# A change to a kernel

A Trainium2 kernel in raw Bass. Each change is traced through the code before it is run; then its result is given, and at the end why.

## The inputs

From the reference program:

~~~python
kernel_name = 'mk_gnn_resnorm_d1_gnn_r32_bd027d'
_drawn_inputs = setup_inputs
def setup_inputs(seed: int=0):
    np.random.seed(seed)
    _w = jnp.asarray
    def _rec_inputs():
        import jax
        import jax.numpy as jnp
        _gk = jax.random.key(seed)
        x = -0.000202 + 1 * jax.random.normal(jax.random.fold_in(_gk, 1), (50000, 128), jnp.float32)
        _s = jax.random.randint(jax.random.fold_in(_gk, 2), (12500,), 0, 50000, jnp.int32)
        _d = jax.random.randint(jax.random.fold_in(_gk, 3), (12500,), 0, 50000, jnp.int32)
        _loop = jnp.arange(50000, dtype=jnp.int32)
        src = jnp.concatenate([_s, _d, _loop])
        dst = jnp.concatenate([_d, _s, _loop])
        _o = jnp.argsort(dst, stable=True)
        src = src[_o]
        dst = dst[_o]
        return (x, src, dst)
    x, src, dst = _rec_inputs()
    def _L0_gnn_setup():
        import jax, jax.numpy as jnp
        import numpy as np
        NUM_LAYERS = 4
        HIDDEN = 128
        N_NODES = 50000
        N_EDGES = 25000
        def _gru_cell(inp, h, w_ih, w_hh, b_ih, b_hh):
            gi = inp @ w_ih.T + b_ih
            gh = h @ w_hh.T + b_hh
            i_r, i_z, i_n = jnp.split(gi, 3, axis=-1)
            h_r, h_z, h_n = jnp.split(gh, 3, axis=-1)
            r = jax.nn.sigmoid(i_r + h_r)
            z = jax.nn.sigmoid(i_z + h_z)
            n = jnp.tanh(i_n + r * h_n)
            return (1.0 - z) * n + z * h
        key = jax.random.key(seed)
        ks = jax.random.split(key, 8)
        s = 1.0 / np.sqrt(HIDDEN)
        node_embed = jax.random.normal(ks[0], (N_NODES, HIDDEN), dtype=jnp.float32)
        edge_index = jax.random.randint(ks[1], (2, N_EDGES), 0, N_NODES, dtype=jnp.int64)
        weight = jax.random.normal(ks[2], (NUM_LAYERS, HIDDEN, HIDDEN), dtype=jnp.float32) * s
        w_ih = jax.random.normal(ks[3], (3 * HIDDEN, HIDDEN), dtype=jnp.float32) * s
        w_hh = jax.random.normal(ks[4], (3 * HIDDEN, HIDDEN), dtype=jnp.float32) * s
        b_ih = jax.random.normal(ks[5], (3 * HIDDEN,), dtype=jnp.float32) * s
        b_hh = jax.random.normal(ks[6], (3 * HIDDEN,), dtype=jnp.float32) * s
        return {'node_embed': node_embed, 'edge_index': edge_index, 'weight': weight, 'w_ih': w_ih, 'w_hh': w_hh, 'b_ih': b_ih, 'b_hh': b_hh}
    _L0_gnn_all = _L0_gnn_setup()
    _L0_gnn_in = {k: v for k, v in _L0_gnn_all.items() if k in ('weight', 'w_ih', 'w_hh', 'b_ih', 'b_hh')}
    del _L0_gnn_all
    return {'x': x, 'src': src, 'dst': dst, 'L0_gnn_weight': _L0_gnn_in['weight'], 'L0_gnn_w_ih': _L0_gnn_in['w_ih'], 'L0_gnn_w_hh': _L0_gnn_in['w_hh'], 'L0_gnn_b_ih': _L0_gnn_in['b_ih'], 'L0_gnn_b_hh': _L0_gnn_in['b_hh']}
def setup_inputs(seed=0):
    import zlib
    import numpy as np
    out = dict(_drawn_inputs(seed))
    spreads = {}
    factors = {}
    for name, (base, spread) in spreads.items():
        noise = np.random.default_rng([zlib.crc32(name.encode()), seed]).standard_normal(out[name].shape)
        drawn = base * np.exp(spread * noise) if base else spread * noise
        out[name] = jnp.asarray(drawn.astype(out[name].dtype))
    for name, factor in factors.items():
        out[name] = (out[name] * factor).astype(out[name].dtype)
    return out
~~~

## The kernel

This version passes the check below. Parts that the changes do not touch are left out, as marked.

~~~python
from contextlib import ExitStack
import concourse.bass as bass
from concourse import mybir
F32 = mybir.dt.float32
F32R = mybir.dt.float32r
I32 = mybir.dt.int32
ALU = mybir.AluOpType
ACT = mybir.ActivationFunctionType
P = 128
D = 128
ROWS = 80
RPP = 5
BLK = ROWS * RPP
TILES = 2
CAP = TILES * P
RING = 5
CHUNK = 120
WCH = 7
WIN = CHUNK * WCH
EPS = 1e-5
V_DIAG = 2
V_ROWS = 10
V_BIAS = 11
V_WEIGHTS = V_BIAS + 1
V_SLOTS = V_WEIGHTS + 9 + 2 * (CAP // 8) - 1 + 3
V_TABLES = V_SLOTS + 1
V_CHECKS = V_TABLES + 3
V_FLAG = V_CHECKS + 1
def build(nc, x, src, dst, weight, w_ih, w_hh, b_ih, b_hh, out):
    N = x.shape[0]
    E = src.shape[0]
    L = weight.shape[0]
    NB = N // BLK
    GROUPS = NB // RING
    EP = NB
    EC = E // EP
    CPR = EC // CHUNK
    NCH = E // CHUNK
    assert NB * BLK == N and GROUPS * RING == NB and EP * EC == E and CPR * CHUNK == EC and NB <= P
    edge_sum = nc.dram_tensor("edge_sum", [N, D], F32, kind="Internal").ap()
    states = [x] + [nc.dram_tensor(f"state_{l}", [N, D], F32, kind="Internal").ap() for l in range(1, L)]
    def rows_of(t, b):
        v = t.rearrange("(b p k) f -> b p (k f)", p=ROWS, k=RPP)
        return v[bass.ds(b, 1), :, :].rearrange("b p m -> (b p) m")
    ctx = ExitStack()
    with ctx:
        def sb(name, shape, dt=F32):
            return ctx.enter_context(nc.sbuf_tensor(name, shape, dt))
        def ps(name, cols):
            return ctx.enter_context(nc.psum_tensor(name, [P, cols], F32))
        def sem(name):
            return ctx.enter_context(nc.semaphore(name))
# ... lines 53 to 90 left out
        before = sb("before", [CHUNK, CHUNK])
# ... lines 92 to 104 left out
        gath = sb("gath", [P, RING, TILES, D])
        g_hi = sb("g_hi", [P, RING, TILES, D], F32R)
# ... lines 107 to 125 left out
        x_rows = sb("x_rows", [ROWS, RING, RPP * D])
# ... lines 127 to 152 left out
        s_xld = [sem(f"x_rows_loaded_{u}") for u in range(RING)]
        s_gath = [sem(f"edges_gathered_{u}") for u in range(RING)]
        s_store = [sem(f"rows_stored_{u}") for u in range(RING)]
        s_pH = sem("h_transposed")
        s_hT = sem("h_copied")
        s_hhi = sem("h_high_parts")
        s_hlo = sem("h_low_parts")
        s_ghi = sem("gathered_high_parts")
        s_glo = sem("gathered_low_parts")
        s_ahi = sem("agg_high_parts")
        s_alo = sem("agg_low_parts")
        s_sel = sem("selection_built")
        s_pA = sem("edges_summed")
        s_agg = sem("agg_made")
        s_R = sem("r_product")
# ... lines 168 to 198 left out
        block = ctx.enter_context(nc.Block())
        def blocks(eng, step):
            for u in range(RING):
                step(0, u, u == 0, False)
            with eng.Fori(1, GROUPS - 1) as i:
                for u in range(RING):
                    step(i, u, False, False)
            for u in range(RING):
                step(GROUPS - 1, u, False, u == RING - 1)
        def after(i, u, k=1):
            i, u = i + (u + k) // RING, (u + k) % RING
            return RING * i + u, u, i
        def exists(i, u, k):
            return not isinstance(i, int) or RING * i + u + k < NB
        def one_by_one(eng, step):
            step(0, True)
            with eng.Fori(1, NB) as b:
                step(b, False)
        @block.sync
        def _(sp):
            sp.dma_start(dst_i[0:EP, :], dst.rearrange("(p j) -> p j", p=EP)).then_inc(s_edges, 16)
            sp.dma_start(src_i[0:EP, :], src.rearrange("(p j) -> p j", p=EP)).then_inc(s_edges, 16)
            sp.wait_ge(s_const, 1)
            sp.dma_start(nxt_i[0:EP - 1, :],
                         dst[1:1 + (EP - 1) * EC].rearrange("(p j) -> p j", j=EC)).then_inc(s_edges, 16)
            sp.dma_start(nxt_i[EP - 1:EP, 0:EC - 1],
                         dst[1 + (EP - 1) * EC:E].rearrange("(p j) -> p j", p=1)).then_inc(s_edges, 16)
            sp.dma_start(w_in[:, :, :], weight.rearrange("l i o -> i l o")).then_inc(s_w, 16)
            sp.dma_start(wih_in[:, :, :], w_ih.rearrange("(c o) k -> o c k", c=3)).then_inc(s_w, 16)
            sp.dma_start(whh_in[:, :, :], w_hh.rearrange("(c o) k -> o c k", c=3)).then_inc(s_w, 16)
            sp.dma_start(bih[:, :], b_ih.rearrange("(c o) -> o c", c=3), allow_slow_non_contiguous=True).then_inc(s_w, 16)
            sp.dma_start(bhh[:, :], b_hh.rearrange("(c o) -> o c", c=3), allow_slow_non_contiguous=True).then_inc(s_w, 16)
            def load(l, b, u):
                sp.dma_start(h_rows[:, u, :], rows_of(states[l], b)).then_inc(s_load[u], 16)
                if l == L - 1:
                    sp.dma_start(x_rows[:, u, :], rows_of(x, b)).then_inc(s_xld[u], 16)
            def store(l, b, u):
                sp.wait_ge(s_o, l * NB + b + 1)
                to = out if l == L - 1 else states[l + 1]
                sp.dma_start(rows_of(to, b), o_rows[:, u, :]).then_inc(s_store[u], 16)
            def fast_path():
                for l in range(L):
                    if l:
                        for u in range(RING):
                            sp.wait_ge(s_store[u], 16 * GROUPS * l)
                        sp.wait_ge(s_pH, l * NB)
                    for u in range(RING):
                        load(l, u, u)
                    with sp.Fori(0, GROUPS - 1) as i:
                        for u in range(RING):
                            b = RING * i + u
                            store(l, b, u)
                            load(l, b + RING, u)
                    for u in range(RING):
                        store(l, NB - RING + u, u)
                for u in range(RING):
                    sp.wait_ge(s_store[u], 16 * GROUPS * L)
            def general_path():
                for l in range(L):
                    if l:
                        sp.wait_ge(s_store[0], 16 * NB * l)
                    with sp.Fori(0, NB) as b:
                        sp.dma_start(rows_of(edge_sum, b), zeros[:, :]).then_inc(s_sum0, 16)
                    sp.wait_ge(s_sum0, 16 * NB * (l + 1))
                    def edge_row(r, first):
                        if not (first and l == 0):
                            sp.wait_ge(s_esc, 16 * (l * NCH + r))
                            sp.nop(nofuse=True)
                        for arr, to in ((src, e_src), (dst, e_dst)):
                            rows = arr.rearrange("(r j o) -> r j o", j=CHUNK, o=1)
                            sp.dma_start(to[:, :], rows[bass.ds(r, 1), :, :].rearrange("r j o -> (r j) o")).then_inc(s_eld[l], 16)
                    edge_row(0, True)
                    with sp.Fori(1, NCH) as r:
                        edge_row(r, False)
                    sp.wait_ge(s_esc, 16 * NCH * (l + 1))
                    def one(b, first):
                        if not (first and l == 0):
                            sp.wait_ge(s_store[0], 16 * (l * NB + b))
                            sp.nop(nofuse=True)
                        load(l, b, 0)
                        sp.dma_start(y_rows[:, 1, :], rows_of(edge_sum, b)).then_inc(s_agld, 16)
                        store(l, b, 0)
                    one_by_one(sp, one)
                sp.wait_ge(s_store[0], 16 * NB * L)
            sp.wait_ge(s_v, V_FLAG)
            flag = sp.value_load(flag_i[0:1, 0:1])
            with sp.If(flag == 0):
                fast_path()
            with sp.Else():
                general_path()
        @block.gpsimd
        def _(pool):
            nc.gpsimd.memset(nxt_i[:, :], N).then_inc(s_const, 1)
            nc.gpsimd.memset(ones[:, :], 1.0).then_inc(s_const, 1)
            nc.gpsimd.memset(ident[:, :], 0.0).then_inc(s_zero, 1)
            nc.gpsimd.iota(node_of_col[:, :], [[1, RPP], [RPP, ROWS]], base=0, channel_multiplier=0,
                           allow_small_or_imprecise_dtypes=True).then_inc(s_const, 1)
            nc.gpsimd.iota(blk_start[:, :], [[0, 1]], base=0, channel_multiplier=BLK,
                           allow_small_or_imprecise_dtypes=True).then_inc(s_const, 1)
            pool.wait_ge(s_zero, 1)
            nc.gpsimd.affine_select(out=ident[:, :], in_=ident[:, :], compare_op=ALU.not_equal, fill=1.0, base=0,
                                    pattern=[[-1, P]], channel_multiplier=1).then_inc(s_const, 1)
            nc.gpsimd.memset(win_dst[:, :], -1).then_inc(s_zero, 1)
            nc.gpsimd.memset(win_src[:, :], 0).then_inc(s_zero, 1)
            nc.gpsimd.memset(gath[:, :, :, :], 0.0).then_inc(s_zero, 1)
            nc.gpsimd.memset(mhalf[:, :], -0.5).then_inc(s_zero, 1)
            nc.gpsimd.memset(zeros[:, :], 0.0).then_inc(s_zero, 1)
            nc.gpsimd.memset(before[:, :], 1.0).then_inc(s_zero, 1)
            pool.wait_ge(s_zero, 7)
            nc.gpsimd.affine_select(out=before[:, :], in_=before[:, :], compare_op=ALU.is_gt, fill=0.0, base=0,
                                    pattern=[[-1, CHUNK]], channel_multiplier=1).then_inc(s_zero, 1)
            pool.wait_ge(s_v, V_ROWS)
# ... lines 311 to 317 left out
            last_node = pool.to_reg(N - 1)
            def split_h(l, b, u):
                pool.wait_ge(s_hhi, l * NB + b + 1)
                nc.gpsimd.tensor_tensor(h_lo[:, u, :], hT[:, u, :], h_hi[:, u, :].bitcast(F32),
                                        ALU.subtract).then_inc(s_hlo, 1)
            def root(l, b, u):
                pool.wait_ge(s_eps, b + 1)
                nc.gpsimd.tensor_tensor(rstd[:, u, :], veps[:, u, :], mhalf[:, :], ALU.pow).then_inc(s_rstd, 1)
            def fast_path():
                for l in range(L):
                    if l:
                        for u in range(RING):
                            pool.wait_ge(s_store[u], 16 * GROUPS * l)
                    def gather(b, u, used):
                        g = l * NB + b
                        if used:
                            pool.wait_ge(s_glo, g - RING + 1)
                            pool.nop(nofuse=True)
                        nc.gpsimd.tensor_copy(idx[:, :, u:u + 1], edge_src[:, :, bass.ds(b, 1)]).then_inc(s_idx, 1)
                        pool.wait_ge(s_idx, g + 1)
                        pool.nop(nofuse=True)
                        for j in range(TILES):
                            pool.indirect_dma_start(
                                out=gath[:, u, j, :], out_offset=None, in_=states[l],
                                in_offset=bass.IndirectOffsetOnAxis(ap=idx[:, j, u:u + 1], axis=0),
                                bounds_check=last_node, oob_is_err=False).then_inc(s_gath[u], 16)
                    def split_gathered(b, u, gathers, used):
                        g = l * NB + b
                        if used:
                            pool.wait_ge(s_pA, g - RING + 1)
                        pool.wait_ge(s_gath[u], 16 * TILES * gathers)
                        pool.nop(nofuse=True)
                        nc.gpsimd.tensor_copy(g_hi[:, u, :, :], gath[:, u, :, :]).then_inc(s_ghi, 1)
                        pool.wait_ge(s_ghi, g + 1)
                        nc.gpsimd.tensor_tensor(g_lo[:, u, :, :], gath[:, u, :, :], g_hi[:, u, :, :].bitcast(F32),
                                                ALU.subtract).then_inc(s_glo, 1)
                    def step(i, u, first, last):
                        if first:
                            for v in range(RING - 1):
                                gather(v, v, l > 0)
                            split_h(l, 0, 0)
                            split_gathered(0, 0, GROUPS * l + 1, l > 0)
                            split_h(l, 1, 1)
                        if exists(i, u, RING - 1):
                            nb, nu, ni = after(i, u, RING - 1)
                            gather(nb, nu, l > 0 or not isinstance(ni, int) or ni > 0)
                        if not last:
                            nb, nu, ni = after(i, u)
                            split_gathered(nb, nu, GROUPS * l + ni + 1, l > 0 or not isinstance(ni, int) or ni > 0)
                        if exists(i, u, 2):
                            split_h(l, *after(i, u, 2)[:2])
                        if l == L - 1:
                            if not first:
                                root(l, *after(i, u, -1)[:2])
                            if last:
                                root(l, RING * i + u, u)
                    blocks(pool, step)
            def general_path():
                for l in range(L):
                    def edge_row(r, first):
                        k = l * NCH + r
                        pool.wait_ge(s_eld[l], 2 * 16 * (r + 1))
                        pool.nop(nofuse=True)
                        for frm, at, to in ((states[l], e_src, e_rows), (edge_sum, e_dst, e_old)):
                            pool.indirect_dma_start(out=to[:, :], out_offset=None, in_=frm,
                                                    in_offset=bass.IndirectOffsetOnAxis(ap=at[:, :], axis=0),
                                                    bounds_check=last_node, oob_is_err=False).then_inc(s_ego[l], 16)
                        pool.wait_ge(s_ev, 5 * (k + 1))
                        pool.nop(nofuse=True)
                        pool.indirect_dma_start(out=edge_sum, in_=e_new[:, :], in_offset=None,
                                                out_offset=bass.IndirectOffsetOnAxis(ap=e_at[:, :], axis=0),
                                                bounds_check=last_node, oob_is_err=False).then_inc(s_esc, 16)
                    edge_row(0, True)
                    with pool.Fori(1, NCH) as r:
                        edge_row(r, False)
                    def one(b, first):
                        split_h(l, b, 0)
                        if l == L - 1:
                            root(l, b, 0)
                    one_by_one(pool, one)
            pool.wait_ge(s_v, V_FLAG)
            flag = pool.value_load(flag_i[0:1, 0:1])
            with pool.If(flag == 0):
                fast_path()
            with pool.Else():
                general_path()
        @block.tensor
        def _(pe):
# ... lines 406 to 415 left out
            for l, bank in enumerate((pZ, pHN, pIN, pH)):
                nc.tensor.matmul(bank[:, 0:3 * D], wT[:, l, :], wihT[:, :], start=True, stop=True).then_inc(s_wf, 1)
            pe.wait_ge(s_v, V_DIAG)
            for m in range(CPR):
                c = m * P
                last = nc.tensor.matmul(pO[0:NB, c:c + EP], ones[0:EP, 0:NB], diag[0:EP, m, 0:EP], start=True, stop=True)
            last.then_inc(s_bc, 1)
            pe.wait_ge(s_v, V_SLOTS)
            for j in range(TILES):
                nc.tensor.transpose(pA[:, j * NB:(j + 1) * NB], slot_dl[0:NB, j * P:(j + 1) * P], ident[0:NB, 0:NB])
            for j in range(TILES):
                last = nc.tensor.transpose(pA[:, (TILES + j) * NB:(TILES + j + 1) * NB],
                                           slot_src[0:NB, j * P:(j + 1) * P], ident[0:NB, 0:NB])
            last.then_inc(s_tab, 1)
            pe.wait_ge(s_v, V_CHECKS)
            pe.wait_ge(s_wfc, L)
            nc.tensor.matmul(pR[0:1, 0:1], checks[0:NB, :], ones[0:NB, 0:1], start=True, stop=True).then_inc(s_flag, 1)
            def at_least(s, value, start):
                if not start:
                    pe.wait_ge(s, value)
            def turn_h(l, b, u, loads, start):
                g = l * NB + b
                pe.wait_ge(s_load[u], 16 * loads)
                at_least(s_hhi, g, start)
                for k in range(RPP):
                    last = nc.tensor.transpose(pH[:, k * ROWS:(k + 1) * ROWS], h_rows[:, u, k * D:(k + 1) * D],
                                               ident[0:ROWS, 0:ROWS])
                last.then_inc(s_pH, 1)
            def sum_edges(l, b, u, start):
                g = l * NB + b
                pe.wait_ge(s_glo, g + 1)
                pe.wait_ge(s_sel, g + 1)
                at_least(s_agg, g, start)
                passes = [(part, j) for j in range(TILES) for part in (g_hi, g_lo)]
                for k, (part, j) in enumerate(passes):
                    last = nc.tensor.matmul(pA[:, 0:BLK], part[:, u, j, :], sel[:, u, j, :],
                                            start=k == 0, stop=k == len(passes) - 1)
                last.then_inc(s_pA, 1)
            def gates(l, b, u, start):
                g = l * NB + b
                pe.wait_ge(s_hlo, g + 1)
                pe.wait_ge(s_alo, g + 1)
                def product(bank, c, sides):
                    passes = []
                    for side in sides:
                        x_hi, x_lo, w_hi, w_lo = {
                            "in": (a_hi, a_lo, wf_hi[:, l, c * D:(c + 1) * D], wf_lo[:, l, c * D:(c + 1) * D]),
                            "state": (h_hi, h_lo, whh_hi[:, c * D:(c + 1) * D], whh_lo[:, c * D:(c + 1) * D])}[side]
                        passes += [(w_hi, x_hi), (w_hi, x_lo), (w_lo, x_hi)]
                    for k, (w, xx) in enumerate(passes):
                        last = nc.tensor.matmul(bank[:, 0:BLK], w, xx[:, u, :], start=k == 0, stop=k == len(passes) - 1)
                    return last
                at_least(s_r, g, start)
                product(pR, 0, ("in", "state")).then_inc(s_R, 1)
                at_least(s_t1, g, start)
                product(pHN, 2, ("state",)).then_inc(s_HN, 1)
                at_least(s_t2, g, start)
                product(pIN, 2, ("in",)).then_inc(s_IN, 1)
                at_least(s_z, g, start)
                product(pZ, 1, ("in", "state")).then_inc(s_Z, 1)
# ... lines 476 to 489 left out
            def fast_path():
                for l in range(L):
                    def step(i, u, first, last):
                        start = first and l == 0
                        if first:
                            turn_h(l, 0, 0, GROUPS * l + 1, start)
                            sum_edges(l, 0, 0, start)
                            turn_h(l, 1, 1, GROUPS * l + 1, False)
                        if exists(i, u, 2):
                            nb, nu, ni = after(i, u, 2)
                            turn_h(l, nb, nu, GROUPS * l + ni + 1, False)
                        if not last:
                            sum_edges(l, *after(i, u)[:2], False)
                        gates(l, RING * i + u, u, start)
                        if not first:
                            pb, pu, _ = after(i, u, -1)
                            turn_back(l, pb, pu, isinstance(i, int) and pb == 0)
                        if last:
                            turn_back(l, RING * i + u, u, False)
                    blocks(pe, step)
            def general_path():
                for l in range(L):
                    def edge_row(r, first):
                        k = l * NCH + r
                        pe.wait_ge(s_ediag, k + 1)
                        nc.tensor.matmul(pZ[0:CHUNK, 0:CHUNK], ones[0:CHUNK, 0:CHUNK], e_diag[:, :],
                                         start=True, stop=True).then_inc(s_ebc, 1)
                        pe.wait_ge(s_ev, 5 * k + 2)
                        pe.wait_ge(s_ego[l], 2 * 16 * (r + 1))
                        nc.tensor.matmul(pHN[0:CHUNK, 0:D], e_same[:, :], e_rows[:, :],
                                         start=True, stop=True).then_inc(s_esum, 1)
                    edge_row(0, True)
                    with pe.Fori(1, NCH) as r:
                        edge_row(r, False)
                    def one(b, first):
                        start = first and l == 0
                        turn_h(l, b, 0, l * NB + b + 1, start)
                        pe.wait_ge(s_agld, 16 * (l * NB + b + 1))
                        at_least(s_agg, l * NB + b, start)
                        for k in range(RPP):
                            last = nc.tensor.transpose(pA[:, k * ROWS:(k + 1) * ROWS], y_rows[:, 1, k * D:(k + 1) * D],
                                                       ident[0:ROWS, 0:ROWS])
                        last.then_inc(s_pA, 1)
                        gates(l, b, 0, start)
                        turn_back(l, b, 0, first)
                    one_by_one(pe, one)
            pe.wait_ge(s_v, V_FLAG)
            flag = pe.value_load(flag_i[0:1, 0:1])
            with pe.If(flag == 0):
                fast_path()
            with pe.Else():
                general_path()
        @block.scalar
        def _(act):
            act.wait_ge(s_wt, 1)
            nc.scalar.copy(wT[:, :, :].rearrange("p l d -> p (l d)"), pH[:, 0:L * D]).then_inc(s_wtc, 1)
            nc.scalar.copy(wihT[:, :], pA[:, 0:3 * D]).then_inc(s_wtc, 1)
            nc.scalar.copy(whh_hi[:, :], pR[:, 0:3 * D]).then_inc(s_wtc, 1)
            for l, bank in enumerate((pZ, pHN, pIN, pH)):
                act.wait_ge(s_wf, l + 1)
                nc.scalar.copy(wf_hi[:, l, :], bank[:, 0:3 * D]).then_inc(s_wfc, 1)
            def copy_h(l, b, u):
                act.wait_ge(s_pH, l * NB + b + 1)
                nc.scalar.copy(hT[:, u, :], pH[:, 0:BLK]).then_inc(s_hT, 1)
                nc.scalar.copy(h_hi[:, u, :], pH[:, 0:BLK]).then_inc(s_hhi, 1)
            def high_part(l, b, u):
                act.wait_ge(s_agg, l * NB + b + 1)
                nc.scalar.copy(a_hi[:, u, :], aggT[:, u, :]).then_inc(s_ahi, 1)
            def gates(l, b, u):
                g = l * NB + b
                act.wait_ge(s_R, g + 1)
                nc.scalar.activation(rg[:, :], pR[:, 0:BLK], ACT.Sigmoid, bias=bsum[:, 0:1]).then_inc(s_r, 1)
                act.wait_ge(s_t2, g + 1)
                nc.scalar.activation(ng[:, :], t2[:, :], ACT.Tanh, bias=bih[:, 2:3]).then_inc(s_n, 1)
                act.wait_ge(s_Z, g + 1)
                nc.scalar.activation(zg[:, :], pZ[:, 0:BLK], ACT.Sigmoid, bias=bsum[:, 1:2]).then_inc(s_z, 1)
            def rows_out(l, b, u, stored):
                g = l * NB + b
                if stored is not None:
                    act.wait_ge(s_store[u], 16 * stored)
                if l < L - 1:
                    act.wait_ge(s_pO, g + 1)
                    nc.scalar.copy(o_rows[:, u, :], pO[0:ROWS, 0:RPP * D]).then_inc(s_o, 1)
                else:
                    act.wait_ge(s_nmr, b + 1)
                    for k in range(RPP):
                        last = nc.scalar.activation(o_rows[:, u, k * D:(k + 1) * D], y_rows[:, u, k * D:(k + 1) * D],
                                                    ACT.Identity, bias=nmr[:, u, k:k + 1], scale=rstd[:, u, k:k + 1])
                    last.then_inc(s_o, 1)
            def fast_path():
                for l in range(L):
                    def earlier(i):
                        return None if l == 0 and isinstance(i, int) and i == 0 else GROUPS * l + i
                    def step(i, u, first, last):
                        if first:
                            copy_h(l, 0, 0)
                            high_part(l, 0, 0)
                            copy_h(l, 1, 1)
                        if exists(i, u, 2):
                            copy_h(l, *after(i, u, 2)[:2])
                        if not last:
                            high_part(l, *after(i, u)[:2])
                        gates(l, RING * i + u, u)
                        if not first:
                            pb, pu, pi = after(i, u, -1)
                            rows_out(l, pb, pu, earlier(pi))
                        if last:
                            rows_out(l, RING * i + u, u, earlier(i))
                    blocks(act, step)
            def general_path():
                for l in range(L):
                    def one(b, first):
                        copy_h(l, b, 0)
                        high_part(l, b, 0)
                        gates(l, b, 0)
                        rows_out(l, b, 0, None if first and l == 0 else l * NB + b)
                    one_by_one(act, one)
            act.wait_ge(s_v, V_FLAG)
            flag = act.value_load(flag_i[0:1, 0:1])
            with act.If(flag == 0):
                fast_path()
            with act.Else():
                general_path()
        @block.vector
        def _(dve):
            steps = [0]
            def done(ins):
                steps[0] += 1
                ins.then_inc(s_v, 1)
                dve.wait_ge(s_v, steps[0])
# ... lines 620 to 691 left out
            assert steps[0] == V_FLAG
            def select(b, u, j):
                ins = v.tensor_scalar(sel[:, u, j, :], node_of_col[:, :], edge_dl[:, j, bass.ds(b, 1)], None, ALU.is_equal)
                if j == TILES - 1:
                    ins.then_inc(s_sel, 1)
            def low_part(l, b, u):
                dve.wait_ge(s_ahi, l * NB + b + 1)
                v.tensor_tensor(a_lo[:, u, :], aggT[:, u, :], a_hi[:, u, :].bitcast(F32), ALU.subtract).then_inc(s_alo, 1)
            def aggregate(l, b, u):
                g = l * NB + b
                dve.wait_ge(s_hT, g + 1)
                dve.wait_ge(s_pA, g + 1)
                v.tensor_tensor(aggT[:, u, :], pA[:, 0:BLK], hT[:, u, :], ALU.add).then_inc(s_agg, 1)
            def n_argument(l, b, u, start):
                g = l * NB + b
                if not start:
                    dve.wait_ge(s_new, g)
                dve.wait_ge(s_HN, g + 1)
                dve.wait_ge(s_r, g + 1)
                v.scalar_tensor_tensor(t1[:, :], pHN[:, 0:BLK], bhh[:, 2:3], rg[:, :],
                                       ALU.add, ALU.mult).then_inc(s_t1, 1)
                dve.wait_ge(s_IN, g + 1)
                dve.wait_ge(s_t1, g + 1)
                v.tensor_tensor(t2[:, :], pIN[:, 0:BLK], t1[:, :], ALU.add).then_inc(s_t2, 1)
            def mix(l, b, u):
                g = l * NB + b
                dve.wait_ge(s_n, g + 1)
                v.tensor_tensor(t1[:, :], hT[:, u, :], ng[:, :], ALU.subtract).then_inc(s_d, 1)
                dve.wait_ge(s_z, g + 1)
                dve.wait_ge(s_d, g + 1)
                v.tensor_tensor(t2[:, :], zg[:, :], t1[:, :], ALU.mult).then_inc(s_e, 1)
                dve.wait_ge(s_e, g + 1)
                v.tensor_tensor(newT[:, u, :], t2[:, :], ng[:, :], ALU.add).then_inc(s_new, 1)
            def normalise(l, b, u, loads):
                dve.wait_ge(s_pO, l * NB + b + 1)
                dve.wait_ge(s_xld[u], 16 * loads)
                v.scalar_tensor_tensor(y_rows[:, u, :], x_rows[:, u, :], 2.0, pO[0:ROWS, 0:RPP * D],
                                       ALU.mult, ALU.add).then_inc(s_y, 1)
                dve.wait_ge(s_y, b + 1)
                for k in range(RPP):
                    last = v.bn_stats(bn[:, u, k, :], y_rows[:, u, k * D:(k + 1) * D])
                last.then_inc(s_bn, 1)
                dve.wait_ge(s_bn, b + 1)
                v.tensor_tensor(mv[:, u, :, 0], bn[:, u, :, 1], bn[:, u, :, 4], ALU.add)
                v.scalar_tensor_tensor(mv[:, u, :, 1], bn[:, u, :, 2], D * EPS, bn[:, u, :, 5], ALU.add, ALU.add)
                v.tensor_tensor(mv[:, u, :, 2], bn[:, u, :, 1], bn[:, u, :, 4], ALU.subtract).then_inc(s_mv, 1)
                dve.wait_ge(s_mv, 2 * b + 1)
                v.scalar_tensor_tensor(mv[:, u, :, 3], mv[:, u, :, 2], 0.25, mv[:, u, :, 2],
                                       ALU.mult, ALU.mult).then_inc(s_mv, 1)
                dve.wait_ge(s_mv, 2 * b + 2)
                v.scalar_tensor_tensor(veps[:, u, :], mv[:, u, :, 1], 1.0 / D, mv[:, u, :, 3],
                                       ALU.mult, ALU.add).then_inc(s_eps, 1)
                dve.wait_ge(s_rstd, b + 1)
                v.scalar_tensor_tensor(nmr[:, u, :], mv[:, u, :, 0], -0.5, rstd[:, u, :],
                                       ALU.mult, ALU.mult).then_inc(s_nmr, 1)
            def fast_path():
                for l in range(L):
                    def step(i, u, first, last):
                        if first:
                            for j in range(TILES):
                                select(0, 0, j)
                            aggregate(l, 0, 0)
                            for j in range(TILES):
                                select(1, 1, j)
                            low_part(l, 0, 0)
                        if not last:
                            aggregate(l, *after(i, u)[:2])
                        if exists(i, u, 2):
                            select(*after(i, u, 2)[:2], 0)
                        if not last:
                            low_part(l, *after(i, u)[:2])
                        n_argument(l, RING * i + u, u, first and l == 0)
                        if exists(i, u, 2):
                            select(*after(i, u, 2)[:2], 1)
                        mix(l, RING * i + u, u)
                        if l == L - 1:
                            if not first:
                                pb, pu, pi = after(i, u, -1)
                                normalise(l, pb, pu, pi + 1)
                            if last:
                                normalise(l, RING * i + u, u, i + 1)
                    blocks(dve, step)
            def general_path():
                dve.wait_ge(s_zero, 8)
                for l in range(L):
                    def edge_row(r, first):
                        k = l * NCH + r
                        dve.wait_ge(s_eld[l], 2 * 16 * (r + 1))
                        v.tensor_copy(e_dstf[:, :], e_dst[:, :]).then_inc(s_ev, 1)
                        dve.wait_ge(s_ev, 5 * k + 1)
                        v.tensor_scalar(e_diag[:, :], ident[0:CHUNK, 0:CHUNK], e_dstf[:, :], None,
                                        ALU.mult).then_inc(s_ediag, 1)
                        dve.wait_ge(s_ebc, k + 1)
                        v.tensor_scalar(e_same[:, :], pZ[0:CHUNK, 0:CHUNK], e_dstf[:, :], None,
                                        ALU.is_equal).then_inc(s_ev, 1)
                        dve.wait_ge(s_ev, 5 * k + 2)
                        v.scalar_tensor_tensor(e_junk[:, :], e_same[:, :], 1.0, before[:, :], ALU.mult, ALU.mult,
                                               accum_out=e_dup[:, :]).then_inc(s_ev, 1)
                        dve.wait_ge(s_ev, 5 * k + 3)
                        v.scalar_tensor_tensor(e_at[:, :], e_dup[:, :], 65536.0, e_dstf[:, :],
                                               ALU.mult, ALU.add).then_inc(s_ev, 1)
                        dve.wait_ge(s_esum, k + 1)
                        v.tensor_tensor(e_new[:, :], pHN[0:CHUNK, 0:D], e_old[:, :], ALU.add).then_inc(s_ev, 1)
                    edge_row(0, True)
                    with dve.Fori(1, NCH) as r:
                        edge_row(r, False)
                    def one(b, first):
                        dve.wait_ge(s_pA, l * NB + b + 1)
                        v.tensor_copy(aggT[:, 0, :], pA[:, 0:BLK]).then_inc(s_agg, 1)
                        low_part(l, b, 0)
                        n_argument(l, b, 0, first and l == 0)
                        mix(l, b, 0)
                        if l == L - 1:
                            normalise(l, b, 0, b + 1)
                    one_by_one(dve, one)
            flag = dve.value_load(flag_i[0:1, 0:1])
            with dve.If(flag == 0):
                fast_path()
            with dve.Else():
                general_path()
_INS = ['x', 'src', 'dst', 'L0_gnn_weight', 'L0_gnn_w_ih', 'L0_gnn_w_hh', 'L0_gnn_b_ih', 'L0_gnn_b_hh']
_OUTS = [((50000, 128), 'float32')]
def kernel(**inputs):
    import numpy as _np
    import concourse.bacc as _bacc
    from concourse import mybir as _mybir
    from concourse.bass_utils import run_bass_kernel_spmd as _run
    nc = _bacc.Bacc("TRN2", target_bir_lowering=False, num_devices=1)
    arrays, args = {}, []
    for name in _INS:
        a = _np.ascontiguousarray(inputs[name])
        arrays[f"in_{name}_dram"] = a
        args.append(nc.dram_tensor(f"in_{name}_dram", a.shape, _mybir.dt.from_np(a.dtype), kind="ExternalInput").ap())
    for i, (shape, dtype) in enumerate(_OUTS):
        dt = _mybir.dt.from_np(_np.dtype(dtype))
        args.append(nc.dram_tensor(f"out_{i}_dram", shape, dt, kind="ExternalOutput").ap())
    build(nc, *args)
    r = _run(nc, [arrays], core_ids=[0])
    got = tuple(r.results[0][f"out_{i}_dram"] for i in range(len(_OUTS)))
    return got[0]
~~~

## The check

Each version is built for the chip and then run in the instruction-level simulator with its race detector on. The run must end, and the outputs must be finite and agree with the reference within bounds. A version can fail by a data race, a semaphore race, a deadlock, NaN or inf, wrong values, a read of memory that it has not written, or a refusal by the build. The simulator fills memory that was never written with NaN and refuses most reads of bytes that still belong to an earlier tile.

## Change 1, to the kernel above

~~~diff
--- before.py
+++ after.py
@@ -341,31 +341,23 @@
                                 out=gath[:, u, j, :], out_offset=None, in_=states[l],
                                 in_offset=bass.IndirectOffsetOnAxis(ap=idx[:, j, u:u + 1], axis=0),
                                 bounds_check=last_node, oob_is_err=False).then_inc(s_gath[u], 16)
-                    def split_gathered(b, u, gathers, used):
-                        g = l * NB + b
-                        if used:
-                            pool.wait_ge(s_pA, g - RING + 1)
-                        pool.wait_ge(s_gath[u], 16 * TILES * gathers)
-                        pool.nop(nofuse=True)
-                        nc.gpsimd.tensor_copy(g_hi[:, u, :, :], gath[:, u, :, :]).then_inc(s_ghi, 1)
-                        pool.wait_ge(s_ghi, g + 1)
+                    def split_gathered(b, u):
+                        pool.wait_ge(s_ghi, l * NB + b + 1)
                         nc.gpsimd.tensor_tensor(g_lo[:, u, :, :], gath[:, u, :, :], g_hi[:, u, :, :].bitcast(F32),
                                                 ALU.subtract).then_inc(s_glo, 1)
                     def step(i, u, first, last):
                         if first:
                             for v in range(RING - 1):
                                 gather(v, v, l > 0)
-                            split_h(l, 0, 0)
-                            split_gathered(0, 0, GROUPS * l + 1, l > 0)
-                            split_h(l, 1, 1)
+                            for v in range(2):
+                                split_h(l, v, v)
+                                split_gathered(v, v)
                         if exists(i, u, RING - 1):
                             nb, nu, ni = after(i, u, RING - 1)
                             gather(nb, nu, l > 0 or not isinstance(ni, int) or ni > 0)
-                        if not last:
-                            nb, nu, ni = after(i, u)
-                            split_gathered(nb, nu, GROUPS * l + ni + 1, l > 0 or not isinstance(ni, int) or ni > 0)
                         if exists(i, u, 2):
                             split_h(l, *after(i, u, 2)[:2])
+                            split_gathered(*after(i, u, 2)[:2])
                         if l == L - 1:
                             if not first:
                                 root(l, *after(i, u, -1)[:2])
@@ -552,6 +544,10 @@
                 act.wait_ge(s_pH, l * NB + b + 1)
                 nc.scalar.copy(hT[:, u, :], pH[:, 0:BLK]).then_inc(s_hT, 1)
                 nc.scalar.copy(h_hi[:, u, :], pH[:, 0:BLK]).then_inc(s_hhi, 1)
+            def high_gathered(l, b, u, gathers):
+                act.wait_ge(s_gath[u], 16 * TILES * gathers)
+                nc.scalar.copy(g_hi[:, u, :, :].rearrange("p j d -> p (j d)"),
+                               gath[:, u, :, :].rearrange("p j d -> p (j d)")).then_inc(s_ghi, 1)
             def high_part(l, b, u):
                 act.wait_ge(s_agg, l * NB + b + 1)
                 nc.scalar.copy(a_hi[:, u, :], aggT[:, u, :]).then_inc(s_ahi, 1)
@@ -583,8 +579,10 @@
                     def step(i, u, first, last):
                         if first:
                             copy_h(l, 0, 0)
+                            high_gathered(l, 0, 0, GROUPS * l + 1)
                             high_part(l, 0, 0)
                             copy_h(l, 1, 1)
+                            high_gathered(l, 1, 1, GROUPS * l + 1)
                         if exists(i, u, 2):
                             copy_h(l, *after(i, u, 2)[:2])
                         if not last:
@@ -595,6 +593,9 @@
                             rows_out(l, pb, pu, earlier(pi))
                         if last:
                             rows_out(l, RING * i + u, u, earlier(i))
+                        if exists(i, u, 2):
+                            nb, nu, ni = after(i, u, 2)
+                            high_gathered(l, nb, nu, GROUPS * l + ni + 1)
                     blocks(act, step)
             def general_path():
                 for l in range(L):
@@ -756,19 +757,22 @@
                             low_part(l, 0, 0)
                         if not last:
                             aggregate(l, *after(i, u)[:2])
-                        if exists(i, u, 2):
-                            select(*after(i, u, 2)[:2], 0)
+                        if not first:
+                            mix(l, *after(i, u, -1)[:2])
                         if not last:
                             low_part(l, *after(i, u)[:2])
                         n_argument(l, RING * i + u, u, first and l == 0)
                         if exists(i, u, 2):
-                            select(*after(i, u, 2)[:2], 1)
-                        mix(l, RING * i + u, u)
+                            for j in range(TILES):
+                                select(*after(i, u, 2)[:2], j)
+                        if last:
+                            mix(l, RING * i + u, u)
                         if l == L - 1:
-                            if not first:
-                                pb, pu, pi = after(i, u, -1)
+                            if not first and RING * i + u != 1 if isinstance(i, int) else True:
+                                pb, pu, pi = after(i, u, -2)
                                 normalise(l, pb, pu, pi + 1)
                             if last:
+                                normalise(l, *after(i, u, -1)[:2], i + 1)
                                 normalise(l, RING * i + u, u, i + 1)
                     blocks(dve, step)
             def general_path():
~~~

### Trace

1. The hunks, in order:
   - Pool `split_gathered`: drops its waits on `s_pA` and `s_gath` and the `g_hi` copy. It keeps a wait on `s_ghi` and the `g_lo` subtract.
   - Pool `step`: the split now runs two blocks ahead, right after `split_h`.
   - ACT gains `high_gathered`: waits `s_gath[u]`, copies `gath` to `g_hi`, increments `s_ghi`.
   - ACT prologue: `high_gathered` for blocks 0 and 1.
   - ACT step end: `high_gathered` of block s+2, after `rows_out`.
   - DVE `step`: `mix(s)` becomes `mix(s-1)` before `low_part(s+1)`. Both selects follow `n_argument`. `normalise` moves from block s-1 to s-2, with two calls at the last step.
   Sizes: NB = 50000/400 = 125, RING = 5, GROUPS = 25, L = 4. Below, s is the block number in a layer.

2. Is the new ACT copy legal? Both sides are SBUF, `[P, TILES*D]` = 256 columns, fp32 to F32R, and the same engine already writes F32R (`wf_hi`, `a_hi`). ScalarE can read and write SBUF. `g_hi[:, u]` is contiguous over j and d, so the rearrange holds. No space is added.

3. Who orders the `gath` read? `act.wait_ge(s_gath[u], 16 * TILES * gathers)` asks for 32 per use of the slot: 32 on layer 0's first trip, 32*25 on its last, and 32*26 for block 0 of layer 1. The next gather into that slot waits `s_glo >= g - RING + 1`, and `g_lo` of that block follows its `s_ghi`. So a later gather cannot fill the count early, and the full count means landed data. The zero fill of `gath` precedes the gathers through `pool.wait_ge(s_zero, 7)`.

4. With the `s_pA` wait gone, can `g_hi` or `g_lo` be overwritten under a matmul? At step s, ACT writes the slot of block s-3. Earlier in that step `high_part(s+1)` waited `s_agg >= g+2`, and `aggregate` waits `s_pA`, so the sums of block s-3 are complete. Pool's `g_lo` write waits on the `s_ghi` that follows. At a layer start slots 0 and 1 held blocks 120 and 121, whose `s_agg` was passed in the previous layer. Closed.

5. Does moving `mix` break `t1`, `t2`, `ng`, `zg`? At s=2: `mix(1)` reads `ng` and `zg` of block 1, then `n_argument(2)` waits `s_new >= g` before writing `t1`. ACT's tanh of block 2 waits `s_t2 >= g+1`, and its `zg` write comes later on the ACT queue. Thus both rewrites follow `mix(1)`. `hT[s-1]` is next rewritten for block s+4 at ACT step s+2, after ACT gates(s+1) waited on `t2` of s+1, which follows `mix(s)`. Closed. The last step runs `mix(123)` and then `mix(124)`, so every block is mixed once.

6. Do the select slots stay safe? `select(s+2)` rewrites the slot of s-3. DVE has already waited `s_pA` for s+1 in `aggregate`. Both j calls follow each other and one increment is given. Closed.

7. Is the condition on `normalise` parsed as intended? `not first and RING * i + u != 1 if isinstance(i, int) else True` groups as (A and B) if int else True. So s=0 and s=1 skip, s=2 gives block 0, and s=124 gives 122, 123, 124. For s=5, `after(1, 0, -2)` gives b=3, u=3, i=0, hence loads 1. Indices and load counts are right.

8. Do layers 0 to 2 run through? At step s, DVE `aggregate(s+1)` needs `s_ghi` of s+1, given at the end of ACT step s-1 (or in the prologue). There `rows_out(s-2)` needs only `s_pO` of s-2. PE issues `turn_back(s-2)` in its step s-1 after gates(s-1), and `mix(s-2)` is early in DVE step s-1. PE gates(s-1) need `s_alo` of s-1, given at DVE step s-2. Nothing in the printed lines circles back. The body of `turn_back` is left out; its use of `s_new` is taken only as a likely wait.

9. The last layer has `rows_out` wait on something else: `act.wait_ge(s_nmr, b + 1)`. ACT step s still calls `rows_out` for `after(i, u, -1)`, block s-1. `s_nmr` comes from `normalise`, now one step later. Is there enough slack? By hand for l = 3:
   - ACT step 0: `copy_h(2)`, `high_part(1)`, gates(0), `high_gathered(2)`.
   - ACT step 1: `copy_h(3)`, `high_part(2)`, gates(1), then `rows_out(0)` waiting `s_nmr >= 1`.
   - DVE step 1: `aggregate(2)`, `mix(0)`, `low_part(2)`, `n_argument(1)`, selects for block 3, no `normalise`.
   - DVE step 2: `aggregate(3)`, `mix(1)`, `low_part(3)`, `n_argument(2)`, selects, and only then `normalise(0)`, which raises `s_nmr` to 1.

10. Can DVE step 2 reach `normalise(0)` while ACT is held? `aggregate(3)` waits `s_pA` of block 3. PE `sum_edges(3)` waits `s_glo`; Pool `split_gathered(3)` waits `s_ghi` of block 3. That increment is `high_gathered(3)`, placed after `rows_out(0)` on ACT. The Trainium skill's PSUM page calls the ScalarE and VectorE queues strict FIFO, and a wait holds what comes after it. So ACT waits for DVE and DVE waits, through PE and Pool, for ACT. A cycle.

11. Could another line break it? Even with `high_gathered` placed earlier, `low_part(3)` needs `s_ahi` from ACT step 2 and `n_argument(2)` needs `s_r` from gates(2), both behind `rows_out(0)`. Among the printed lines `s_nmr` is incremented only in `normalise`. The omitted vector lines are setup before the flag, so they have no place in this loop. Before the change `normalise(0)` ran at DVE step 1, which needed only ACT work issued before `rows_out(0)`.

12. Pool's `root(0)` at step 1 waits `s_eps >= 1`, also from `normalise(0)`. Pool issues `split_gathered(3)` before it, but Pool stops there too.

13. Weighing: buffer reuse and counts hold in the traced lines, and no earlier fault appears in layers 0 to 2. The wait cycle in layer 3, step 1 does not depend on timing, and the random edges take the fast path if the flag is 0, as the kernel intends. Forecast: the run stops with ACT in `rows_out(0)`, DVE in `aggregate(3)`, PE in `sum_edges(3)` and Pool waiting on `s_ghi`.

Verdict before the run: it deadlocks (chance of passing: 3 in 100).

### Result

The version deadlocked.

~~~text
DeadlockException: Deadlock detected!
simulate(): machine quiescent with 21 timeline(s) still parked — deadlock:
  core 0 I-1593: parked on SemWait { wait: SyncWait { sync_type: semaphore, id: 135, ant_name: Some("gathered_high_parts"), wait_mode: sem_ge_imm, wait_value: Some(379), wait_reg: None }, receive_overhead_ns: 35 }
  core 0 I-4280: parked on SemWait { wait: SyncWait { sync_type: semaphore, id: 136, ant_name: Some("gathered_low_parts"), wait_mode: sem_ge_imm, wait_value: Some(379), wait_reg: None }, receive_overhead_ns: 12 }
  core 0 I-6324: parked on SemWait { wait: SyncWait { sync_type: semaphore, id: 161, ant_name: Some("shift_made"), wait_mode: sem_ge_imm, wait_value: Some(1), wait_reg: None }, receive_overhead_ns: 8 }
[cut]
~~~

## Trying a fix

Steps 9 and 10 found it: 379 = 3*125 + 3 + 1 is block 3 of layer 3, in Pool's `s_ghi` wait and PE's `s_glo` wait; `shift_made` at 1 is likely ACT's `s_nmr` wait. ACT's `rows_out` must also trail by two blocks there.

~~~diff
--- before.py
+++ after.py
@@ -589,8 +589,12 @@
                             high_part(l, *after(i, u)[:2])
                         gates(l, RING * i + u, u)
-                        if not first:
-                            pb, pu, pi = after(i, u, -1)
+                        lag = 2 if l == L - 1 else 1
+                        if not isinstance(i, int) or RING * i + u >= lag:
+                            pb, pu, pi = after(i, u, -lag)
                             rows_out(l, pb, pu, earlier(pi))
                         if last:
+                            if l == L - 1:
+                                pb, pu, pi = after(i, u, -1)
+                                rows_out(l, pb, pu, earlier(pi))
                             rows_out(l, RING * i + u, u, earlier(i))
                         if exists(i, u, 2):
~~~

ACT step s now waits for `normalise(s-2)`, which DVE step s reaches after `gates(s)`; Pool gives `root(s-2)` in its step s-1. Blocks 122, 123 and 124 close the layer in order. Stores come later, but `load(s+2)` needs only `s_o` of s-3, given at ACT step s-1. Ring slots of `y_rows` and `rstd` stay ordered through `s_r`. The left-out `turn_back` waits are the main risk, likely a small one. Chance of passing: 85 in 100.

The patched version passed the check.

The run confirms that the cycle is gone and that the last layer's outputs agree with the reference; it was not run on a chip. The patch cures the fault, and the last layer's `rows_out` and stores come a block later. "must also trail" is too strong: by the printed waits, `normalise` back at s-1 with Pool's `root` ahead of `split_gathered` would also do (not run). The forecast guessed at `turn_back`'s left-out waits.

## Why change 1 failed

The rule is from code and skill: the ScalarE and VectorE queues are strict FIFO, so a wait holds all behind it, and work behind a consumer's wait cannot feed that wait's producer.

In the passing kernel `normalise(0)` ran in DVE step 1 and Pool made `g_hi`, so no gathered copy stood behind `rows_out(0)` on ACT. A chip would hang too (not run): these semaphore waits cannot be met.

The trace in hindsight. The forecast was right, by the real cause. Steps 9 and 10 decided it. The printed messages bear out step 13 for ACT, PE and Pool; DVE's place follows from the code, as its line is not among those printed. Step 1's two `normalise` calls at the last step are those of the `if last` branch alone; step 7 gives the full three.

Step 8 is false in "needs only `s_pO` of s-2": after the first group of layer 0, `rows_out` also waits `s_store[u]`. Step 12's "Pool stops there too" is false if it means the wait in `root(0)`: Pool parks earlier, in `split_gathered(3)`, and does not reach `root(0)`.

The failing run settled that the fast path ran and that layers 0 to 2 did not block it. Step 8's `turn_back` wait was a guess about left-out lines, and the verdict did not need it.

To carry over. When a stage in a software pipeline is moved later, recheck every consumer's lag on the other in-order queues: work placed behind a consumer's wait must not be needed for the increment that meets that wait.
